# A change to a kernel

A Trainium2 kernel in raw Bass for eight cores. Each change is traced through the code before it is run; then its result is given, and at the end why.

## The inputs

From the reference program:

~~~python
kernel_name = 'mk_adj_resnorm_d1_adj_r2_4d41e1'
_drawn_inputs = setup_inputs
def setup_inputs(seed: int=0):
    np.random.seed(seed)
    _w = jnp.asarray
    def _rec_inputs():
        import jax
        import jax.numpy as jnp
        _gk = jax.random.key(seed)
        x = -0.003407 + 1.001 * jax.random.normal(jax.random.fold_in(_gk, 1), (64, 128, 64), jnp.float32)
        _w = (1.0 + jnp.arange(128, dtype=jnp.float32)) ** (-0.5)
        _w = _w / _w.mean()
        _pij = jnp.clip(0.125 * _w[:, None] * _w[None, :], 0.0, 1.0)
        _a = jax.random.uniform(jax.random.fold_in(_gk, 2), (64, 128, 128)) < _pij
        _a = jnp.logical_or(_a, jnp.swapaxes(_a, -1, -2))
        _a = jnp.logical_or(_a, jnp.eye(128, dtype=bool))
        _af = _a.astype(jnp.float32)
        _af = _af * jax.random.uniform(jax.random.fold_in(_gk, 3), (64, 128, 128), jnp.float32, 0.05, 0.999994)
        adj = _af
        return (x, adj)
    x, adj = _rec_inputs()
    def _L0_gnn_setup():
        import jax, jax.numpy as jnp
        import numpy as np
        B, N, F_IN, H = (4, 256, 64, 128)
        key = jax.random.key(seed)
        ks = jax.random.split(key, 14)
        s = lambda fan_in: 1.0 / np.sqrt(fan_in)
        inp = {'x': jax.random.normal(ks[0], (B, N, F_IN), dtype=jnp.float32), 'adj': jax.random.uniform(ks[1], (B, N, N), dtype=jnp.float32), 'skip_conn': 0, 'W_e1': jax.random.uniform(ks[2], (2 * F_IN, H), minval=-s(2 * F_IN), maxval=s(2 * F_IN)), 'b_e1': jax.random.uniform(ks[3], (H,), minval=-s(2 * F_IN), maxval=s(2 * F_IN)), 'W_e2': jax.random.uniform(ks[4], (H, H), minval=-s(H), maxval=s(H)), 'b_e2': jax.random.uniform(ks[5], (H,), minval=-s(H), maxval=s(H)), 'W_n1': jax.random.uniform(ks[6], (H, H), minval=-s(H), maxval=s(H)), 'b_n1': jax.random.uniform(ks[7], (H,), minval=-s(H), maxval=s(H)), 'W_n2': jax.random.uniform(ks[8], (H, H), minval=-s(H), maxval=s(H)), 'b_n2': jax.random.uniform(ks[9], (H,), minval=-s(H), maxval=s(H)), 'W_out': jax.random.uniform(ks[10], (F_IN + H, F_IN), minval=-s(F_IN + H), maxval=s(F_IN + H)), 'b_out': jax.random.uniform(ks[11], (F_IN + H,), minval=-s(F_IN + H), maxval=s(F_IN + H))[:F_IN]}
        return inp
    _L0_gnn_all = _L0_gnn_setup()
    _L0_gnn_in = {k: v for k, v in _L0_gnn_all.items() if k in ('W_e1', 'b_e1', 'W_e2', 'b_e2', 'W_n1', 'b_n1', 'W_n2', 'b_n2', 'W_out', 'b_out')}
    del _L0_gnn_all
    return {'x': x, 'adj': adj, 'L0_gnn_W_e1': _L0_gnn_in['W_e1'], 'L0_gnn_b_e1': _L0_gnn_in['b_e1'], 'L0_gnn_W_e2': _L0_gnn_in['W_e2'], 'L0_gnn_b_e2': _L0_gnn_in['b_e2'], 'L0_gnn_W_n1': _L0_gnn_in['W_n1'], 'L0_gnn_b_n1': _L0_gnn_in['b_n1'], 'L0_gnn_W_n2': _L0_gnn_in['W_n2'], 'L0_gnn_b_n2': _L0_gnn_in['b_n2'], 'L0_gnn_W_out': _L0_gnn_in['W_out'], 'L0_gnn_b_out': _L0_gnn_in['b_out']}
def setup_inputs(seed=0):
    import zlib
    import numpy as np
    out = dict(_drawn_inputs(seed))
    spreads = {}
    factors = {'L0_gnn_b_e1': 4.353, 'L0_gnn_b_n1': 8.0, 'L0_gnn_b_n2': 3.846}
    for name, (base, spread) in spreads.items():
        noise = np.random.default_rng([zlib.crc32(name.encode()), seed]).standard_normal(out[name].shape)
        drawn = base * np.exp(spread * noise) if base else spread * noise
        out[name] = jnp.asarray(drawn.astype(out[name].dtype))
    for name, factor in factors.items():
        out[name] = (out[name] * factor).astype(out[name].dtype)
    return out
~~~

## The kernel

This version passes the check below. Lines that stand in the diff are not repeated here, as marked.

~~~python
from contextlib import ExitStack
import concourse.bass as bass
from concourse import mybir
ALU = mybir.AluOpType
ACT = mybir.ActivationFunctionType
F32 = mybir.dt.float32
BF16 = mybir.dt.bfloat16
CORES = 8
# ... lines 9 to 42 stand in the diff
        def ps(name, shape):
            return ctx.enter_context(nc.psum_tensor(name, shape, F32))
        def sem(name):
            return ctx.enter_context(nc.semaphore(name))
        first_pack = sb("first_pack", [F + 1, 2 * H + N])
        w_v, w_u = first_pack[:, 0:H], first_pack[:, H:2 * H]
        first_x = first_pack[:, 2 * H:2 * H + N]
        w_e2_sb = sb("w_e2_sb", [H, H])
        w_n1_sb = sb("w_n1_sb", [H, H])
# ... lines 52 to 101 stand in the diff
        first_y_act = sem("first_y_act")
# ... lines 103 to 176 stand in the diff
            for b in range(B):
                pool.wait_ge(vu_saved, b + 1)
# ... lines 179 to 191 stand in the diff
            nc.scalar.activation(root_in[:], root_in[:], ACT.Sqrt)
            def save_vu(b):
                act.wait_ge(vu_done, b + 1)
                if b >= 2:
# ... lines 196 to 217 stand in the diff
                for n in range(TJ):
                    ins = nc.scalar.activation(y_ring[:, tile // 2, tile % 2 * TJ + n, :], vu[:, 0, 0, :],
# ... lines 220 to 242 stand in the diff
        def _(dve):
# ... lines 244 to 249 stand in the diff
                    ins = nc.vector.tensor_scalar(y_ring[:, tile // 2, tile % 2 * TJ + n, :], vu_ps[:, 0:N],
                                                  vu[:, 0, 1, tile * TJ + n:tile * TJ + n + 1], 0.0,
                                                  ALU.add, ALU.max)
                    if n % HALF == HALF - 1:
                        ins.then_inc(first_y_dve, 1)
# ... lines 255 to 348 stand in the diff
                nc.tensor.matmul(vu_ps[:, N:2 * N], w_u, nodes, start=True, stop=True).then_inc(vu_done, 1)
# ... lines 350 to 389 stand in the diff
            for _ in range(WARM_UP):
                nc.tensor.matmul(z_ps[:, 0, 0:HALF, :].rearrange("p j i -> p (j i)"), zeros[:, 0:H], zeros[:],
                                 start=True, stop=True)
            pe.wait_ge(edge_weights_in, DMA * len(edge_weights))
            for b in range(B):
                for t in range(TILES):
                    for half in range(2):
# ... lines 397 to 406 stand in the diff
           L0_gnn_W_n2, L0_gnn_b_n2, L0_gnn_W_out, L0_gnn_b_out):
    import numpy as np
    import concourse.bacc as bacc
    from concourse.bass_utils import run_bass_kernel_spmd
    def laid(a):
        return np.ascontiguousarray(a)
    def column(a):
        return laid(np.asarray(a).reshape(-1, 1))
# ... lines 415 to 432 stand in the diff
    for core in range(CORES):
# ... lines 434 to 441 stand in the diff
    out = nc.dram_tensor("out", (per_core,) + x.shape[1:], F32, kind="ExternalOutput").ap()
    build_gnn(nc, *args, out)
    result = run_bass_kernel_spmd(nc, in_maps, core_ids=list(range(CORES)))
    return np.concatenate([core["out"] for core in result.results], axis=0)
~~~

## The check

Each version is built for the chip and then run in the instruction-level simulator with its race detector on. The run must end, and the outputs must be finite and agree with the reference within bounds. A version can fail by a data race, a semaphore race, a deadlock, NaN or inf, wrong values, a read of memory that it has not written, or a refusal by the build. The simulator fills memory that was never written with NaN and refuses most reads of bytes that still belong to an earlier tile. The race detector takes semaphore waits and drains, with what follows from them, as order. Queue order serves between TensorE's matmuls and transposes, except in the row-tile case below; on another engine it does not order a compute instruction's write after an earlier compute instruction's read, whatever the distance. It also counts as data races, when nothing orders them, two engines on one PSUM bank and 32-partition quadrant, reads included; two matmuls from different row tiles of one tiling mode into one bank and quadrant; and two Pool instructions in which different Q7 cores both read or both write the same 16 partitions, the cores being counted from each operand's start partition. A wait on an engine's compute instruction covers its earlier compute instructions. Most reads of SBUF or PSUM bytes last written under another tensor's name are refused, padding included.

## Change 1, to the kernel above

~~~diff
--- before.py
+++ after.py
@@ -9,34 +9,27 @@
 TJ = 8
 BANK = 512
 Z_RING = 3
-Y_RING = 4
-Y_AHEAD = 4
+Y_RING = 5
+P_RING = 3
+A_RING = 6
 CHUNK = 4
-RAW_CHUNKS = (0, 1, 2)
 FIRST_Y = 3
 WARM_UP = 4
-DIRECT = 2
-RAW_AT = 3
+WIDE = (2, 4, 6, 10, 12, 14)
 DMA = 16
 LN_EPS = 1e-5
-PE_UV, PE_NODE, PE_CORRECTION = 1, (5, 8, 11), 14
-ACT_UV, ACT_NODE, ACT_ROOT = 3, (6, 9), 14
-DVE_CORRECT, DVE_NORM = 28, (21, 22, 23, 24, 28, 29, 30, 31)
-def build_gnn(nc, x, x_t, adj_t, adj_raw, pack, w_e2, b_e2, b_e2_row, w_n1, b_n1, w_n2, b_n2, w_out,
-              b_out, out):
-    B, N, F = x.shape
+PE_UV, PE_ROWS, PE_NODE = 1, 9, (4, 8, 13)
+ACT_UV, ACT_PREP, ACT_ROWS, ACT_NODE, ACT_ROOT = 1, 2, 6, (2, 5), 7
+DVE_NORM = (0, 1, 2, 3, 4)
+def build_gnn(nc, x_t, adj_t, adj_n, pack, w_e2, b_e2, w_n1, b_n1, w_n2, b_n2, w_out, b_out, eye, out):
+    F, B, N = x_t.shape
     H = w_e2.shape[0]
     TILES = N // TJ
     PAIRS = TILES // 2
-    CHUNKS = TILES // CHUNK
+    ALL = TILES * B
+    CHUNKS = ALL // CHUNK
     HALF = BANK // N
-    RAW = len(RAW_CHUNKS)
-    RAW_TILES = tuple(CHUNK * q + RAW_AT for q in RAW_CHUNKS)
-    RELU_TILES = tuple(t for t in range(TILES) if t not in RAW_TILES)
     assert N == 128 and H == 128 and TJ == 2 * HALF
-    assert 2 * (RAW_TILES[-1] + 1) <= DVE_CORRECT
-    assert CHUNK % 2 == 0 and (RAW_AT + Y_AHEAD) % 2 == 1 and 0 < FIRST_Y <= Y_AHEAD
-    assert RAW_CHUNKS == tuple(range(RAW_CHUNKS[0], RAW_CHUNKS[0] + RAW))
     with ExitStack() as ctx:
         def sb(name, shape, dt=F32):
             return ctx.enter_context(nc.sbuf_tensor(name, shape, dt))
@@ -52,50 +45,55 @@
         w_n2_sb = sb("w_n2_sb", [H, H])
         w_out_x = sb("w_out_x", [F + 1, F])
         w_out_h = sb("w_out_h", [H, F])
+        eye_sb = sb("eye_sb", [F, F])
         b_e2_sb = sb("b_e2_sb", [H, 1])
         neg_b_e2 = sb("neg_b_e2", [H, 1])
-        b_e2_rows = sb("b_e2_rows", [N, H])
         b_n1_sb = sb("b_n1_sb", [H, 1])
         b_n2_sb = sb("b_n2_sb", [H, 1])
+        b_wide = sb("b_wide", [H, N])
+        b_rows = sb("b_rows", [N, H])
+        mean_x = sb("mean_x", [F + 1, 1])
+        mean_h = sb("mean_h", [H, 1])
+        spare_x = sb("spare_x", [F + 1, F])
+        spare_h = sb("spare_h", [H, F])
         x_ones = sb("x_ones", [F + 1, B, N])
-        x_nat = sb("x_nat", [N, B, F])
-        adj_raw_sb = sb("adj_raw_sb", [N, B, RAW * TJ])
-        adj_wide = sb("adj_wide", [H, CHUNKS, CHUNK, TJ, N])
+        adj_nat = sb("adj_nat", [N, B, N])
+        adj_wide = sb("adj_wide", [H, A_RING, CHUNK, TJ, N])
         vu = sb("vu", [H, 2, 2, N])
         y_ring = sb("y_ring", [H, Y_RING, 2 * TJ, N])
+        prod = sb("prod", [H, P_RING, TJ, N])
         agg = sb("agg", [H, 2, N])
         node1 = sb("node1", [H, N])
         node2 = sb("node2", [H, N])
-        res = sb("res", [N, F])
-        dev = sb("dev", [N, F])
-        y_out = sb("y_out", [N, F])
+        squares = sb("squares", [N, F])
         total = sb("total", [N, 1])
-        squares = sb("squares", [N, 1])
         var4 = sb("var4", [N, 1])
-        std2 = sb("std2", [N, 1])
         inv2 = sb("inv2", [N, 1])
         std = sb("std", [N, 1])
         rstd = sb("rstd", [N, 1])
+        quarter_eps = sb("quarter_eps", [N, 1])
+        y_out = sb("y_out", [N, 2, F])
         root_in = sb("root_in", [N, 1])
         zeros = sb("zeros", [H, BANK], BF16)
         z_ps = ps("z_ps", [H, Z_RING, TJ, N])
+        vu_bank = ps("vu_bank", [H, BANK])
+        vu_ps = vu_bank[:, 0:2 * N]
         node_bank = ps("node_bank", [H, BANK])
-        vu_ps = node_bank[:, 0:2 * N]
-        node_ps = node_bank[:, 2 * N:3 * N]
-        correction_ps = node_bank[:, 3 * N:3 * N + RAW * TJ]
+        node_ps = node_bank[:, 0:N]
+        dev_ps = node_bank[:, N:N + F]
+        std2 = node_bank[:, N + F:N + F + 1]
         first_pack_in = sem("first_pack_in")
         edge_weights_in = sem("edge_weights_in")
         node_weights_in = sem("node_weights_in")
         x_in = sem("x_in")
-        x_nat_in = sem("x_nat_in")
-        adj_raw_in = sem("adj_raw_in")
+        adj_nat_in = sem("adj_nat_in")
         ones_set = sem("ones_set")
         neg_b_set = sem("neg_b_set")
         root_in_set = sem("root_in_set")
         zeros_set = sem("zeros_set")
-        first_adj_in = [sem(f"first_adj_in_{t}") for t in range(CHUNK + DIRECT - 1)]
-        low_in = [sem(f"low_in_{q}") for q in range(CHUNKS)]
-        high_in = [sem(f"high_in_{q}") for q in range(CHUNKS)]
+        eps_set = sem("eps_set")
+        first_adj_in = [sem(f"first_adj_in_{t}") for t in range(CHUNK)]
+        adj_in = [sem(f"adj_in_{s}") for s in range(A_RING)]
         vu_done = sem("vu_done")
         vu_saved = sem("vu_saved")
         first_y_dve = sem("first_y_dve")
@@ -103,74 +101,65 @@
         y_sum = sem("y_sum")
         y_ready = sem("y_ready")
         z_ready = sem("z_ready")
-        e_ready = sem("e_ready")
-        half_agg = sem("half_agg")
-        correction_done = sem("correction_done")
-        agg_whole = sem("agg_whole")
+        z_free = sem("z_free")
+        wide_summed = sem("wide_summed")
+        eye_added = sem("eye_added")
+        means_done = sem("means_done")
+        out_weights_set = sem("out_weights_set")
+        b_wide_set = sem("b_wide_set")
+        rows_mm = sem("rows_mm")
+        rows_set = sem("rows_set")
         node_mm = sem("node_mm")
         node_act = sem("node_act")
+        squared = sem("squared")
+        root_done = sem("root_done")
         norm_step = sem("norm_step")
-        root_done = sem("root_done")
         stored = sem("stored")
         NORM = len(DVE_NORM)
-        ROOT_AT = 4
         edge_weights = ((w_e2_sb[:], w_e2), (b_e2_sb[:], b_e2))
         node_weights = ((w_n1_sb[:], w_n1), (w_n2_sb[:], w_n2), (w_out_x[0:F], w_out[0:F]),
                         (w_out_x[F:F + 1], b_out), (w_out_h[:], w_out[F:F + H]), (b_n1_sb[:], b_n1),
-                        (b_n2_sb[:], b_n2), (b_e2_rows[:], b_e2_row.partition_broadcast(N)))
-        y_runs = {0: [(n,) for n in range(FIRST_Y, Y_AHEAD + 1)]}
-        for tile in range(1, TILES * B):
-            ahead = tile + Y_AHEAD
-            if ahead >= TILES * B or (tile + 1) % TILES in RAW_TILES:
-                y_runs[tile] = []
-            else:
-                y_runs[tile] = [(ahead - 1, ahead) if tile % TILES in RAW_TILES else (ahead,)]
-        in_order = [run for tile in range(TILES * B) for run in y_runs[tile]]
-        y_relus = {n: count + 1 for count, run in enumerate(in_order) for n in run}
-        def landed(b, q):
-            return b if q < DIRECT else b + 1
+                        (b_n2_sb[:], b_n2), (eye_sb[:], eye))
+        def wide(tile):
+            return tile % TILES in WIDE
+        def wides(tile):
+            return sum(wide(n) for n in range(tile + 1))
+        def freed(tile, half):
+            before = sum(1 if wide(n) else 2 for n in range(tile))
+            return before + (1 if wide(tile) else half + 1)
         block = ctx.enter_context(nc.Block())
         @block.sync
         def _(sp):
+            def adj_chunk(c):
+                if c >= A_RING:
+                    sp.wait_ge(z_free, freed((c - A_RING) * CHUNK + CHUNK - 1, 1))
+                b, q = divmod(c, TILES // CHUNK)
+                src = adj_t[b, q * CHUNK * TJ:(q + 1) * CHUNK * TJ, :].rearrange("j i -> (j i)")
+                sp.dma_start(adj_wide[:, c % A_RING].rearrange("p t j i -> p (t j i)"),
+                             src.partition_broadcast(H)).then_inc(adj_in[c % A_RING], DMA)
+            def store(b):
+                sp.wait_ge(norm_step, NORM * (b + 1))
+                sp.dma_start(out[b], y_out[:, b % 2, :]).then_inc(stored, DMA)
             sp.dma_start(first_pack[:], pack).then_inc(first_pack_in, DMA)
             for dst, src in edge_weights:
                 sp.dma_start(dst, src).then_inc(edge_weights_in, DMA)
-            def adj_low(b, q):
-                if b:
-                    sp.wait_ge(half_agg, 2 * (TILES * (b - 1) + CHUNK * (q + 1)))
-                src = adj_t[b, q * CHUNK * TJ:(q + 1) * CHUNK * TJ, :].rearrange("j i -> (j i)")
-                low = adj_wide[0:H // 2, q].rearrange("p t j i -> p (t j i)")
-                sp.dma_start(low, src.partition_broadcast(H // 2)).then_inc(low_in[q], DMA)
-            def adj_high(b, q):
-                sp.wait_ge(low_in[q], DMA * landed(b, q))
-                sp.dma_start(adj_wide[H // 2:H, q], adj_wide[0:H // 2, q]).then_inc(high_in[q], DMA)
-            def store(b):
-                sp.wait_ge(norm_step, NORM * (b + 1))
-                sp.dma_start(out[b], y_out[:]).then_inc(stored, DMA)
             for t in range(CHUNK):
                 src = adj_t[0, t * TJ:(t + 1) * TJ, :].rearrange("j i -> (j i)")
                 sp.dma_start(adj_wide[:, 0, t].rearrange("p j i -> p (j i)"), src.partition_broadcast(H)
                              ).then_inc(first_adj_in[t], DMA)
                 if t == 1:
                     sp.dma_start(x_ones[0:F], x_t).then_inc(x_in, DMA)
-            for q in range(1, DIRECT):
-                src = adj_t[0, q * CHUNK * TJ:(q + 1) * CHUNK * TJ, :].rearrange("j i -> (j i)")
-                sp.dma_start(adj_wide[:, q].rearrange("p t j i -> p (t j i)"), src.partition_broadcast(H)
-                             ).then_inc(first_adj_in[CHUNK + q - 1], DMA)
-            adj_low(0, DIRECT)
-            for chunk in range(DIRECT, B * CHUNKS):
-                if chunk + 1 < B * CHUNKS:
-                    adj_low(*divmod(chunk + 1, CHUNKS))
-                adj_high(*divmod(chunk, CHUNKS))
-                if chunk == DIRECT:
-                    for dst, src in node_weights:
-                        sp.dma_start(dst, src).then_inc(node_weights_in, DMA)
-                    sp.dma_start(adj_raw_sb[:], adj_raw).then_inc(adj_raw_in, DMA)
-                    sp.dma_start(x_nat[:], x.rearrange("b n f -> n b f")).then_inc(x_nat_in, DMA)
-                if chunk % CHUNKS == CHUNKS - 1 and chunk // CHUNKS >= 2:
-                    store(chunk // CHUNKS - 2)
-            store(B - 2)
-            store(B - 1)
+            adj_chunk(1)
+            for dst, src in node_weights:
+                sp.dma_start(dst, src).then_inc(node_weights_in, DMA)
+            sp.dma_start(adj_nat[:], adj_n).then_inc(adj_nat_in, DMA)
+            for c in range(2, CHUNKS):
+                adj_chunk(c)
+                b, q = divmod(c, TILES // CHUNK)
+                if q == TILES // CHUNK - 1 and b >= 3:
+                    store(b - 3)
+            for b in range(B - 3, B):
+                store(b)
             sp.wait_ge(stored, DMA * B)
         @block.gpsimd
         def _(pool):
@@ -179,13 +168,17 @@
                 for p in range(PAIRS):
                     pair = PAIRS * b + p
                     if pair >= Y_RING:
-                        pool.wait_ge(z_ready, 2 * (pair - Y_RING + 1))
+                        pool.wait_ge(z_ready, 4 * (pair - Y_RING + 1))
                     lo, at = max(0, FIRST_Y - 2 * pair) * TJ, p * 2 * TJ
                     if lo >= 2 * TJ:
                         continue
                     v = vu[:, b % 2, 0, :].unsqueeze(1).broadcast_to([H, 2 * TJ - lo, N])
                     u = vu[:, b % 2, 1, at + lo:at + 2 * TJ].unsqueeze(2).broadcast_to([H, 2 * TJ - lo, N])
                     nc.gpsimd.tensor_tensor(y_ring[:, pair % Y_RING, lo:, :], v, u, ALU.add).then_inc(y_sum, 1)
+                    if pair == 4:
+                        pool.wait_ge(node_weights_in, DMA * len(node_weights))
+                        nc.gpsimd.tensor_tensor(w_out_x[0:F], w_out_x[0:F], eye_sb[:], ALU.add
+                                                ).then_inc(eye_added, 1)
         @block.scalar
         def _(act):
             act.wait_ge(root_in_set, 1)
@@ -196,22 +189,51 @@
                     act.wait_ge(y_sum, PAIRS * (b - 1) - FIRST_Y // 2)
                 nc.scalar.activation(vu[:, b % 2].rearrange("p s i -> p (s i)"), vu_ps, ACT.Copy
                                      ).then_inc(vu_saved, 1)
-            def relu_y(run):
-                act.wait_ge(y_sum, run[0] // 2 + 1 - FIRST_Y // 2)
-                slot = y_ring[:, run[0] // 2 % Y_RING, run[0] % 2 * TJ:(run[-1] % 2 + 1) * TJ, :]
+            def relu_y(pair):
+                act.wait_ge(y_sum, pair + 1 - FIRST_Y // 2)
+                lo = max(0, FIRST_Y - 2 * pair) * TJ
+                slot = y_ring[:, pair % Y_RING, lo:, :]
                 nc.scalar.activation(slot, slot, ACT.Relu).then_inc(y_ready, 1)
-            def relu_e(b, t):
-                tile = TILES * b + t
-                act.wait_ge(z_ready, tile + 1)
-                z = z_ps[:, tile % Z_RING]
-                nc.scalar.activation(z, z, ACT.Relu, bias=b_e2_sb[:]).then_inc(e_ready, 1)
+            def sum_wide(tile):
+                b, t = divmod(tile, TILES)
+                act.wait_ge(z_free, freed(tile, 1))
+                for n in range(TJ):
+                    p = prod[:, (wides(tile) - 1) % P_RING, n, :]
+                    ins = nc.scalar.activation(p, p, ACT.Copy,
+                                               accum_out=agg[:, b % 2, t * TJ + n:t * TJ + n + 1])
+                ins.then_inc(wide_summed, 1)
+            def prepare():
+                act.wait_ge(edge_weights_in, DMA * len(edge_weights))
+                act.wait_ge(zeros_set, 1)
+                nc.scalar.activation(b_wide[:], zeros[:, 0:N], ACT.Identity, bias=b_e2_sb[:]
+                                     ).then_inc(b_wide_set, 1)
+                act.wait_ge(node_weights_in, DMA * len(node_weights))
+                nc.scalar.activation(spare_h[:], w_out_h[:], ACT.Copy, scale=-1.0 / F, accum_out=mean_h[:]
+                                     ).then_inc(means_done, 1)
+                act.wait_ge(eye_added, 1)
+                nc.scalar.activation(spare_x[:], w_out_x[:], ACT.Copy, scale=-1.0 / F, accum_out=mean_x[:]
+                                     ).then_inc(means_done, 1)
+                act.wait_ge(means_done, 2)
+                nc.scalar.activation(w_out_h[:], w_out_h[:], ACT.Identity, bias=mean_h[:]
+                                     ).then_inc(out_weights_set, 1)
+                nc.scalar.activation(w_out_x[:], w_out_x[:], ACT.Identity, bias=mean_x[:]
+                                     ).then_inc(out_weights_set, 1)
+            def save_rows():
+                act.wait_ge(rows_mm, 1)
+                nc.scalar.activation(b_rows[:], node_ps, ACT.Copy).then_inc(rows_set, 1)
             def node_relu(b, layer):
                 dst, bias = ((node1, b_n1_sb), (node2, b_n2_sb))[layer]
                 act.wait_ge(node_mm, 3 * b + layer + 1)
                 nc.scalar.activation(dst[:], node_ps, ACT.Relu, bias=bias[:]).then_inc(node_act, 1)
             def root(b):
-                act.wait_ge(norm_step, NORM * b + ROOT_AT)
-                nc.scalar.activation(std2[:], var4[:], ACT.Sqrt).then_inc(root_done, 1)
+                act.wait_ge(node_mm, 3 * b + 3)
+                if b:
+                    act.wait_ge(norm_step, NORM * b)
+                nc.scalar.activation(squares[:], dev_ps, ACT.Square, accum_out=total[:]).then_inc(squared, 1)
+                act.wait_ge(squared, b + 1)
+                act.wait_ge(eps_set, 1)
+                nc.scalar.activation(std2, total[:], ACT.Sqrt, bias=quarter_eps[:], scale=0.25 / F
+                                     ).then_inc(root_done, 1)
             save_vu(0)
             act.wait_ge(vu_saved, 1)
             for tile in range(1, FIRST_Y, 2):
@@ -220,23 +242,26 @@
                                                ACT.Relu, bias=vu[:, 0, 1, tile * TJ + n:tile * TJ + n + 1])
                     if n % HALF == HALF - 1:
                         ins.then_inc(first_y_act, 1)
-            act.wait_ge(edge_weights_in, DMA * len(edge_weights))
+            relu_y(FIRST_Y // 2)
             for b in range(B):
-                for t in range(TILES):
-                    if t in RELU_TILES:
-                        relu_e(b, t)
-                    for run in y_runs[TILES * b + t]:
-                        relu_y(run)
-                    if t == ACT_UV and b + 1 < B:
+                for p in range(PAIRS):
+                    pair = PAIRS * b + p
+                    if pair + 2 < PAIRS * B:
+                        relu_y(pair + 2)
+                    for tile in (2 * pair, 2 * pair + 1):
+                        if wide(tile):
+                            sum_wide(tile)
+                    if p == ACT_UV and b + 1 < B:
                         save_vu(b + 1)
-                    if b and t == ACT_NODE[0]:
-                        act.wait_ge(node_weights_in, DMA * len(node_weights))
-                    if b and t in ACT_NODE:
-                        node_relu(b - 1, ACT_NODE.index(t))
-                    if b and b < B - 1 and t == ACT_ROOT:
+                    if b == 0 and p == ACT_PREP:
+                        prepare()
+                    if b == 0 and p == ACT_ROWS:
+                        save_rows()
+                    if b and p in ACT_NODE:
+                        node_relu(b - 1, ACT_NODE.index(p))
+                    if b and p == ACT_ROOT:
                         root(b - 1)
             node_relu(B - 1, 0)
-            root(B - 2)
             node_relu(B - 1, 1)
             root(B - 1)
         @block.vector
@@ -244,6 +269,7 @@
             nc.vector.memset(root_in[:], 1.0).then_inc(root_in_set, 1)
             nc.vector.memset(zeros[:], 0.0).then_inc(zeros_set, 1)
             nc.vector.memset(x_ones[F:F + 1].rearrange("p b n -> p (b n)"), 1.0).then_inc(ones_set, 1)
+            nc.vector.memset(quarter_eps[:], 0.25 * LN_EPS).then_inc(eps_set, 1)
             dve.wait_ge(vu_saved, 1)
             for tile in range(0, FIRST_Y, 2):
                 for n in range(TJ):
@@ -255,94 +281,78 @@
             dve.wait_ge(edge_weights_in, DMA * len(edge_weights))
             nc.vector.tensor_scalar(neg_b_e2[:], b_e2_sb[:], -1.0, None, ALU.mult).then_inc(neg_b_set, 1)
             dve.wait_ge(neg_b_set, 1)
-            def aggregate(b, t, half):
-                tile = TILES * b + t
-                raw = t in RAW_TILES
-                if half == 0 and raw:
-                    dve.wait_ge(z_ready, tile + 1)
-                elif half == 0:
-                    dve.wait_ge(e_ready, len(RELU_TILES) * b + RELU_TILES.index(t) + 1)
-                if half == 0 and tile < CHUNK:
+            def adj_landed(tile):
+                c = tile // CHUNK
+                if c == 0:
                     dve.wait_ge(first_adj_in[tile], DMA)
-                elif half == 0 and tile < DIRECT * CHUNK and t % CHUNK == 0:
-                    dve.wait_ge(first_adj_in[CHUNK + t // CHUNK - 1], DMA)
-                elif half == 0 and t % CHUNK == 0:
-                    dve.wait_ge(low_in[t // CHUNK], DMA * landed(b, t // CHUNK))
-                    dve.wait_ge(high_in[t // CHUNK], DMA * landed(b, t // CHUNK))
+                elif tile % CHUNK == 0:
+                    dve.wait_ge(adj_in[c % A_RING], DMA * (c // A_RING + (c % A_RING != 0)))
+            def adj_of(tile):
+                return adj_wide[:, tile // CHUNK % A_RING, tile % CHUNK]
+            def narrow_half(tile, half):
+                b, t = divmod(tile, TILES)
+                dve.wait_ge(z_ready, 2 * tile + half + 1)
                 for n in range(half * HALF, (half + 1) * HALF):
                     j = t * TJ + n
                     e = z_ps[:, tile % Z_RING, n, :]
                     ins = nc.vector.scalar_tensor_tensor(
-                        out=e, in0=e, scalar=neg_b_e2[:] if raw else 0.0,
-                        in1=adj_wide[:, t // CHUNK, t % CHUNK, n, :], op0=ALU.max, op1=ALU.mult,
-                        accum_out=agg[:, b % 2, j:j + 1])
-                ins.then_inc(half_agg, 1)
-            def correct(b):
-                dve.wait_ge(correction_done, b + 1)
-                dve.wait_ge(half_agg, 2 * (TILES * b + RAW_TILES[-1] + 1))
-                raw = agg[:, b % 2].rearrange("p (q j) -> p q j", q=CHUNKS)[
-                    :, RAW_CHUNKS[0]:RAW_CHUNKS[0] + RAW, RAW_AT * TJ:(RAW_AT + 1) * TJ]
-                nc.vector.tensor_tensor(raw, raw, correction_ps.rearrange("p (q j) -> p q j", q=RAW),
-                                        ALU.add).then_inc(agg_whole, 1)
+                        out=e, in0=e, scalar=neg_b_e2[:], in1=adj_of(tile)[:, n, :], op0=ALU.max,
+                        op1=ALU.mult, accum_out=agg[:, b % 2, j:j + 1])
+                ins.then_inc(z_free, 1)
+            def wide_whole(tile):
+                dve.wait_ge(z_ready, 2 * tile + 2)
+                if wides(tile) > P_RING:
+                    dve.wait_ge(wide_summed, wides(tile) - P_RING)
+                ins = nc.vector.scalar_tensor_tensor(
+                    out=prod[:, (wides(tile) - 1) % P_RING], in0=z_ps[:, tile % Z_RING], scalar=neg_b_e2[:],
+                    in1=adj_of(tile), op0=ALU.max, op1=ALU.mult)
+                ins.then_inc(z_free, 1)
             def norm(b, step):
                 if step == 0:
-                    dve.wait_ge(node_mm, 3 * b + 3)
-                    if b == 0:
-                        dve.wait_ge(x_nat_in, DMA)
-                    ins = nc.vector.scalar_tensor_tensor(out=res[:], in0=node_ps[:, 0:F], scalar=0.0,
-                                                         in1=x_nat[:, b, :], op0=ALU.add, op1=ALU.add,
-                                                         accum_out=total[:])
-                elif step == ROOT_AT:
+                    dve.wait_ge(squared, b + 1)
+                    ins = nc.vector.tensor_scalar(var4[:], total[:], 0.25 / F, 0.25 * LN_EPS, ALU.mult,
+                                                  ALU.add)
+                if step == 1:
                     dve.wait_ge(root_done, b + 1)
-                else:
-                    dve.wait_ge(norm_step, NORM * b + step)
-                if step == 1:
-                    ins = nc.vector.scalar_tensor_tensor(out=dev[:], in0=total[:].broadcast_to([N, F]),
-                                                         scalar=-1.0 / F, in1=res[:], op0=ALU.mult,
-                                                         op1=ALU.add)
+                    ins = nc.vector.reciprocal(inv2[:], std2)
                 if step == 2:
-                    ins = nc.vector.scalar_tensor_tensor(out=res[:], in0=dev[:], scalar=1.0, in1=dev[:],
-                                                         op0=ALU.mult, op1=ALU.mult, accum_out=squares[:])
+                    dve.wait_ge(norm_step, NORM * b + 2)
+                    ins = nc.vector.scalar_tensor_tensor(out=std[:], in0=var4[:], scalar=inv2[:], in1=std2,
+                                                         op0=ALU.mult, op1=ALU.add)
                 if step == 3:
-                    ins = nc.vector.tensor_scalar(var4[:], squares[:], 0.25 / F, 0.25 * LN_EPS, ALU.mult,
-                                                  ALU.add)
+                    dve.wait_ge(norm_step, NORM * b + 3)
+                    ins = nc.vector.reciprocal(rstd[:], std[:])
                 if step == 4:
-                    ins = nc.vector.reciprocal(inv2[:], std2[:])
-                if step == 5:
-                    ins = nc.vector.scalar_tensor_tensor(out=std[:], in0=var4[:], scalar=inv2[:],
-                                                         in1=std2[:], op0=ALU.mult, op1=ALU.add)
-                if step == 6:
-                    ins = nc.vector.reciprocal(rstd[:], std[:])
-                if step == 7:
-                    if b:
-                        dve.wait_ge(stored, DMA * b)
-                    ins = nc.vector.tensor_scalar(y_out[:], dev[:], rstd[:], None, ALU.mult)
+                    dve.wait_ge(norm_step, NORM * b + 4)
+                    if b >= 2:
+                        dve.wait_ge(stored, DMA * (b - 1))
+                    ins = nc.vector.tensor_scalar(y_out[:, b % 2, :], dev_ps, rstd[:], None, ALU.mult)
                 ins.then_inc(norm_step, 1)
             for b in range(B):
                 for t in range(TILES):
+                    tile = TILES * b + t
+                    adj_landed(tile)
                     for half in range(2):
-                        aggregate(b, t, half)
-                        if 2 * t + half == DVE_CORRECT:
-                            correct(b)
+                        if not wide(tile):
+                            narrow_half(tile, half)
+                        elif half == 1:
+                            wide_whole(tile)
                         for step, at in enumerate(DVE_NORM):
-                            if b and at == 2 * t + half and (b < B - 1 or step == 0):
-                                norm(b - 1, step)
-            for step in range(1, NORM):
-                norm(B - 2, step)
-            for step in range(NORM):
-                norm(B - 1, step)
+                            if b >= 2 and at == 2 * t + half:
+                                norm(b - 2, step)
+            for b in (B - 2, B - 1):
+                for step in range(NORM):
+                    norm(b, step)
         @block.tensor
         def _(pe):
             def vu_products(b):
                 if b == 0:
                     pe.wait_ge(first_pack_in, DMA)
-                else:
-                    if b == 1:
-                        pe.wait_ge(first_y_dve, (FIRST_Y + 1) // 2 * 2)
-                        pe.wait_ge(x_in, DMA)
-                        pe.wait_ge(ones_set, 1)
-                    if b >= 2:
-                        pe.wait_ge(agg_whole, b - 1)
+                if b == 1:
+                    pe.wait_ge(first_y_dve, (FIRST_Y + 1) // 2 * 2)
+                    pe.wait_ge(x_in, DMA)
+                    pe.wait_ge(ones_set, 1)
+                if b:
                     pe.wait_ge(vu_saved, b)
                 nodes = x_ones[:, b, :] if b else first_x
                 nc.tensor.matmul(vu_ps[:, 0:N], w_v, nodes, start=True, stop=True)
@@ -350,40 +360,40 @@
             def z_half(tile, half):
                 if tile < FIRST_Y:
                     pe.wait_ge(first_y_act if tile % 2 else first_y_dve, tile // 2 * 2 + half + 1)
-                elif half == 0:
-                    pe.wait_ge(y_ready, y_relus[tile])
+                elif half == 0 and (tile % 2 == 0 or tile == FIRST_Y):
+                    pe.wait_ge(y_ready, tile // 2 + 1 - FIRST_Y // 2)
                 if tile >= Z_RING:
-                    pe.wait_ge(half_agg, 2 * (tile - Z_RING) + half + 1)
+                    pe.wait_ge(z_free, freed(tile - Z_RING, half))
                 at = tile % 2 * TJ + half * HALF
                 y = y_ring[:, tile // 2 % Y_RING, at:at + HALF, :].rearrange("p j i -> p (j i)")
                 z = z_ps[:, tile % Z_RING, half * HALF:(half + 1) * HALF, :].rearrange("p j i -> p (j i)")
-                mm = nc.tensor.matmul(z, w_e2_sb[:], y, start=True, stop=True)
-                if half == 1:
-                    mm.then_inc(z_ready, 1)
-            def correction(b):
-                if b == 0:
-                    pe.wait_ge(node_weights_in, DMA * len(node_weights))
-                    pe.wait_ge(adj_raw_in, DMA)
-                    pe.wait_ge(vu_saved, min(2, B))
-                else:
-                    pe.wait_ge(norm_step, NORM * (b - 1) + 1)
-                nc.tensor.matmul(correction_ps, b_e2_rows[:], adj_raw_sb[:, b, :], start=True, stop=True
-                                 ).then_inc(correction_done, 1)
+                nc.tensor.matmul(z, w_e2_sb[:], y, start=True, stop=True).then_inc(z_ready, 1)
+            def bias_rows():
+                pe.wait_ge(node_weights_in, DMA * len(node_weights))
+                pe.wait_ge(b_wide_set, 1)
+                nc.tensor.matmul(node_ps, b_wide[:], w_n1_sb[:], start=True, stop=True).then_inc(rows_mm, 1)
             def node_product(b, layer):
                 if layer == 0:
-                    pe.wait_ge(half_agg, 2 * TILES * (b + 1))
-                    pe.wait_ge(agg_whole, b + 1)
-                    pe.wait_ge(vu_saved, min(b + 3, B))
-                    nc.tensor.matmul(node_ps, w_n1_sb[:], agg[:, b % 2], start=True, stop=True
+                    if b == 0:
+                        pe.wait_ge(rows_set, 1)
+                        pe.wait_ge(adj_nat_in, DMA)
+                    if b >= 1:
+                        pe.wait_ge(norm_step, NORM * b)
+                    nc.tensor.matmul(node_ps, b_rows[:], adj_nat[:, b, :], start=True, stop=False)
+                    pe.wait_ge(z_free, freed(TILES * (b + 1) - 1, 1))
+                    pe.wait_ge(wide_summed, wides(TILES * (b + 1) - 1))
+                    nc.tensor.matmul(node_ps, w_n1_sb[:], agg[:, b % 2], start=False, stop=True
                                      ).then_inc(node_mm, 1)
                 if layer == 1:
                     pe.wait_ge(node_act, 2 * b + 1)
                     nc.tensor.matmul(node_ps, w_n2_sb[:], node1[:], start=True, stop=True
                                      ).then_inc(node_mm, 1)
                 if layer == 2:
+                    if b == 0:
+                        pe.wait_ge(out_weights_set, 2)
                     pe.wait_ge(node_act, 2 * b + 2)
-                    nc.tensor.matmul(node_ps[:, 0:F], x_ones[:, b, :], w_out_x[:], start=True, stop=False)
-                    nc.tensor.matmul(node_ps[:, 0:F], node2[:], w_out_h[:], start=False, stop=True
+                    nc.tensor.matmul(dev_ps, x_ones[:, b, :], w_out_x[:], start=True, stop=False)
+                    nc.tensor.matmul(dev_ps, node2[:], w_out_h[:], start=False, stop=True
                                      ).then_inc(node_mm, 1)
             vu_products(0)
             pe.wait_ge(zeros_set, 1)
@@ -397,10 +407,10 @@
                         z_half(TILES * b + t, half)
                     if t == PE_UV and b + 1 < B:
                         vu_products(b + 1)
+                    if b == 0 and t == PE_ROWS:
+                        bias_rows()
                     if b and t in PE_NODE:
                         node_product(b - 1, PE_NODE.index(t))
-                    if t == PE_CORRECTION:
-                        correction(b)
             for layer in range(3):
                 node_product(B - 1, layer)
 def kernel(x, adj, L0_gnn_W_e1, L0_gnn_b_e1, L0_gnn_W_e2, L0_gnn_b_e2, L0_gnn_W_n1, L0_gnn_b_n1,
@@ -415,18 +425,16 @@
     def row(a):
         return laid(np.asarray(a).reshape(1, -1))
     x, adj = np.asarray(x), np.asarray(adj)
-    x_t, adj_t = x.transpose(2, 0, 1), adj.transpose(0, 2, 1)
-    raw_nodes = [(CHUNK * q + RAW_AT) * TJ + n for q in RAW_CHUNKS for n in range(TJ)]
-    adj_raw = adj[:, :, raw_nodes].transpose(1, 0, 2)
+    x_t, adj_t, adj_n = x.transpose(2, 0, 1), adj.transpose(0, 2, 1), adj.transpose(1, 0, 2)
     w_e1, hidden = np.asarray(L0_gnn_W_e1), np.asarray(L0_gnn_W_e2).shape[0]
     for_v = np.concatenate([w_e1[x.shape[2]:], np.zeros((1, hidden), w_e1.dtype)])
     for_u = np.concatenate([w_e1[:x.shape[2]], row(L0_gnn_b_e1)])
     ones = np.ones((1, x.shape[1]), x.dtype)
     weights = {
-        "w_e2": laid(L0_gnn_W_e2), "b_e2": column(L0_gnn_b_e2), "b_e2_row": laid(L0_gnn_b_e2),
+        "w_e2": laid(L0_gnn_W_e2), "b_e2": column(L0_gnn_b_e2),
         "w_n1": laid(L0_gnn_W_n1), "b_n1": column(L0_gnn_b_n1),
         "w_n2": laid(L0_gnn_W_n2), "b_n2": column(L0_gnn_b_n2),
-        "w_out": laid(L0_gnn_W_out), "b_out": row(L0_gnn_b_out),
+        "w_out": laid(L0_gnn_W_out), "b_out": row(L0_gnn_b_out), "eye": np.eye(x.shape[2], dtype=x.dtype),
     }
     per_core = x.shape[0] // CORES
     in_maps = []
@@ -434,8 +442,8 @@
         mine = slice(core * per_core, (core + 1) * per_core)
         first_x = np.concatenate([x_t[:, core * per_core], ones])
         pack = np.concatenate([for_v, for_u, first_x], axis=1)
-        in_maps.append({"x": laid(x[mine]), "x_t": laid(x_t[:, mine]), "adj_t": laid(adj_t[mine]),
-                        "adj_raw": laid(adj_raw[:, mine]), "pack": laid(pack), **weights})
+        in_maps.append({"x_t": laid(x_t[:, mine]), "adj_t": laid(adj_t[mine]), "adj_n": laid(adj_n[:, mine]),
+                        "pack": laid(pack), **weights})
     nc = bacc.Bacc("TRN2", target_bir_lowering=False, num_devices=1)
     args = [nc.dram_tensor(name, a.shape, mybir.dt.from_np(a.dtype), kind="ExternalInput").ap()
             for name, a in in_maps[0].items()]
~~~

### Trace

1. The hunks in diff order:
 - Constants: `Y_RING` 5, `P_RING` 3, `A_RING` 6, `WIDE` tiles, `DVE_NORM` with 5 steps.
 - Tensors: new `eye_sb`, `b_wide`, `b_rows`, `mean_*`, `spare_*`, `adj_nat`, `prod`; `y_out` gets two slots; `vu_bank` and `node_bank` are split; `std2` moves to PSUM.
 - Semaphores: `z_free`, `wide_summed`, `adj_in` per slot, `squared` and others.
 - SP: adjacency ring of chunks, stores three batches late.
 - Pool: z_ready now 4 per pair; adds the identity into `w_out_x`.
 - ACT: relu by pair, `sum_wide`, `prepare`, `save_rows`, `root`.
 - DVE: `narrow_half`, `wide_whole`, five norm steps.
 - PE: z_ready per half, `bias_rows`, new node products.
 - Host: `adj_n`, `eye`; `x`, `adj_raw`, `b_e2_row` dropped.

2. Space. PSUM: `z_ps` is 3·8·128·4 = 12288 bytes, 6 banks, plus two one-bank tensors: 8 of 8. SBUF: `adj_wide` 98304, `y_ring` 40960, `prod` 12288, and `x_ones` and `adj_nat` 4096 each; the rest is near 11 KiB, so about 171,000 bytes per partition. The Trainium skill gives about 208 KiB usable. It fits.

3. Algebra. relu(z+b)·a equals max(z,−b)·a + b·a. `bias_rows` makes out[n,k] = Σ b[h]·w_n1[h,k]; `adj_n[n,b,j]` = adj[b,n,j], so the first matmul adds that value times Σ_n adj[n,j]. This is the removed correction, passed through w_n1. Adding `eye` to `w_out_x` gives the residual; subtracting row means (bias row included) centres the output. std2 = sqrt(var/4+eps/4), and var4/std2+std2 is the full standard deviation. The values agree.

4. Are the output weights rewritten in place safely? Pool waits for all node weights before the add; ACT waits `eye_added` 1, then `means_done` 2 before both in-place Identity writes. PE waits `out_weights_set` 2. `eye_sb` and `mean_*` are written before their reads. Closed.

5. Y ring. Pair 0 has lo = 24 and is skipped by Pool; pair 1 gives y_sum 1. `relu_y(1)` waits 1 and raises y_ready to 1; PE tile 3 waits 1, tile 4 waits 2. Pool pair 5 waits z_ready 4, all four halves of pair 0; pair 63 waits 236, pair 58 read. `save_vu(2)` waits y_sum 7, Pool pair 7, the last of batch 0. Closed.

6. Z ring. Tiles 0 and 1 free 2 each, wide tile 2 frees 1: `freed(2,1)` = 5. PE tile 3 half 0 waits 1, tile 5 waits 5. The wide read waits z_ready 2·tile+2, so both banks are complete. It takes one PSUM and one SBUF input and writes SBUF, which is legal. The two halves of a narrow tile lie in different banks. Closed.

7. Prod ring. Wide tile numbers count from 1; the fourth uses slot 0 and waits wide_summed 1, `sum_wide` of the first. ACT waits `z_free` before it reads. PE waits wide_summed 6(b+1) before agg. Later agg writes follow z_ready of tiles issued after that matmul, and completion order of matmuls is program order. Closed.

8. Adjacency ring. Chunk 6 waits freed(3,1) and raises `adj_in[0]` to 16, where DVE waits 16; chunk 7 reaches 32 on `adj_in[1]`, waited as 2. Chunk 31, slot 1, waits for chunk 25. Each `adj_in` semaphore has one DMA in flight, since its next DMA follows DVE's use of the previous one. Closed.

9. Could `node_bank` collide? PE layer 0 of batch b waits norm_step 5b, so DVE's reads of `std2` and `dev_ps` have ended. Layers 1 and 2 wait for the ACT relus; root waits node_mm 3b+3 and norm_step 5b; DVE step 1 waits root_done. For batch 0, `rows_set` orders the earlier read. The accumulation group of layer 0 has no other matmul into that bank inside it. Closed.

10. Waiting cycles. In batch 1, PE products at t = 4, 8, 13 are met by ACT at p = 2, 5, 7, after y pairs 4, 7 and 9 are prepared. Root(0) precedes norm(0) at batch 2 halves 0 to 4, and product(1,0) follows at t = 4. In batch 0, `prepare` at p = 2 needs Pool pair 4, which has no z wait; `bias_rows` at t = 9 precedes `save_rows` at p = 6. No cycle.

11. The output store. `if b >= 2: dve.wait_ge(stored, DMA * (b - 1))`, and SP issues `sp.dma_start(out[b], y_out[:, b % 2, :]).then_inc(stored, DMA)`. Norm(2) step 4 rewrites slot 0 and waits 16, meant as store(0). Can store(1) be in flight by then? Store(1) waits norm_step 10, norm(1) at the start of DVE batch 3, and stands after chunk 19, which waits for chunk 13, DVE batch 3. Norm(2) runs at DVE batch 4. So store(1) may be issued before the wait of 16.

12. Does anything finish store(0) before store(1) is issued? SP waits on `stored` only at the end. Norm(1) has no stored wait, since b is below 2. So both may be in flight on one semaphore. The Trainium skill's DMA page says such a wait can be met by the later DMA's early engine increments, and that completion on one issuing queue is not FIFO. Store(1) can supply part of the 16 while an engine of store(0) still reads slot 0. The last case is the same: norm(7) waits 96 for stores 0 to 5 while store(6), allowed by norm_step 35, may be running. The old line waited `DMA * b`, every earlier store, with one slot.

13. Other norm hazards: step 4 waits for steps 0 to 3, so the next `var4` write is ordered after its read; `total` is rewritten only after norm_step 5b. Closed.

14. Forecast: values, space, rings and banks hold. The one open place is the `stored` wait at a middle count, which increments of two unordered stores can meet; its consequence would be a rewrite of `y_out` under a running read. The race detector should name the semaphore. The doubt is whether it takes stores of one queue as ordered.

Verdict before the run: it fails with a semaphore race (chance of passing: 27 in 100).

### Result

The version failed with a semaphore race.

~~~text
SemaphoreRace: DVE (I-2037) waits for semaphore $140 stored >= 80, which can be met by SP (I-135) (incremented it to 80) and also by SP (I-137) (incremented it to 96): on hardware the wait may pass after either.
~~~

## Trying a fix

Steps 11 and 12 found this fault. Here b = 6 makes DVE (I-2037) wait for `DMA * 5` = 80; SP (I-135) is store(4), the fifth, and SP (I-137) is store(5), the sixth, raising `stored` to 96. A semaphore for each `y_out` slot keeps both stores in flight.

~~~diff
--- before.py
+++ after.py
@@ -115,5 +115,5 @@
         root_done = sem("root_done")
         norm_step = sem("norm_step")
-        stored = sem("stored")
+        stored = [sem(f"stored_{s}") for s in range(2)]
         NORM = len(DVE_NORM)
         edge_weights = ((w_e2_sb[:], w_e2), (b_e2_sb[:], b_e2))
@@ -140,5 +140,5 @@
             def store(b):
                 sp.wait_ge(norm_step, NORM * (b + 1))
-                sp.dma_start(out[b], y_out[:, b % 2, :]).then_inc(stored, DMA)
+                sp.dma_start(out[b], y_out[:, b % 2, :]).then_inc(stored[b % 2], DMA)
             sp.dma_start(first_pack[:], pack).then_inc(first_pack_in, DMA)
             for dst, src in edge_weights:
@@ -161,5 +161,6 @@
             for b in range(B - 3, B):
                 store(b)
-            sp.wait_ge(stored, DMA * B)
+            for s in range(2):
+                sp.wait_ge(stored[s], DMA * ((B + 1 - s) // 2))
         @block.gpsimd
         def _(pool):
@@ -326,5 +327,5 @@
                     dve.wait_ge(norm_step, NORM * b + 4)
                     if b >= 2:
-                        dve.wait_ge(stored, DMA * (b - 1))
+                        dve.wait_ge(stored[b % 2], DMA * (b // 2))
                     ins = nc.vector.tensor_scalar(y_out[:, b % 2, :], dev_ps, rstd[:], None, ALU.mult)
                 ins.then_inc(norm_step, 1)
~~~

Norm(b) now waits for the b // 2 earlier stores of its own slot. The next increment there is store(b), which waits for norm_step 5(b+1) and so follows this wait. Norm(6) needs 48 from stores 0, 2 and 4; the end needs 64 on each. One semaphore is added and no wait needs a later store than before. A fault hidden behind the first remains the main risk, small because the message came from batch 6. Chance of passing: 88 in 100.

The patched version passed the check.

The pass confirms that one semaphore per `y_out` slot clears the reported wait and that no second fault was hidden behind it in this check; the patched version was not run on a chip. The patch cures the fault: store(b), the next increment on `stored[b % 2]`, follows norm(b)'s wait. Both slots and two stores in flight remain, for one more semaphore. No other place needs mending.

## Why change 1 failed

The rule that decides the case is in the Trainium skill's DMA page: with two DMAs in flight on one semaphore, early engine completions of the later one can fill the count. Before the change, one `y_out` slot and `dve.wait_ge(stored, DMA * b)` made every earlier store land before the next was allowed. A chip could rewrite slot 0 under store(4)'s read and send wrong rows; not run.

The trace in hindsight. The forecast was right. Step 12 decided it: two stores in flight on one semaphore, with a wait that expects only the earlier. Its example, norm(2) waiting for 16, has the same shape but is a false step. By then DVE has waited for chunk 16, which SP issues after store(0). Both transfers span 128 partitions and use all 16 engines, and each engine's increment lands after its earlier writes, so store(0) has landed. Norm(6) has no such cover, since store(4) follows chunk 31, the last adjacency load; that is likely why the report comes only there. Step 12's norm(7) case, 96 for stores 0 to 5, recounts correctly and has no such load wait either. The doubt in step 14, whether stores of one queue count as ordered, is settled for the reported wait: the checker let store(4) and store(5) both meet it. The failing run does not show whether norm(7)'s later wait would be reported.

To carry over. When a change double-buffers a DMA's source and relaxes a wait from all earlier stores to all but the newest, check whether the newest store can already be in flight on the same semaphore. If it can, the count alone does not say which store landed: the rewrite is safe only when another wait already covers the earlier stores, as for norm(2), or when the newest store is counted elsewhere or ordered after the wait or after the stores that it counts.
